# Placement of the GpSimd zero fill of the unused query-pack rows, between kernel start and the lead step

A Trainium2 kernel in raw Bass, reviewed for correctness before it was run.

## The reference

~~~python
import numpy as np
import jax
import jax.numpy as jnp
def _softmax(x, axis=-1):
    return jax.nn.softmax(x, axis=axis)
def _gelu(x):
    return jax.nn.gelu(x, approximate=True)
def _silu(x):
    return jax.nn.silu(x)
def _sigmoid(x):
    return jax.nn.sigmoid(x)
def _layernorm(x, axis=-1, eps=1e-05):
    m = jnp.mean(x, axis=axis, keepdims=True)
    v = jnp.var(x, axis=axis, keepdims=True)
    return (x - m) / jnp.sqrt(v + eps)
def _scatter_add(tgt, idx, src, axis=0):
    return tgt.at[idx].add(src)
def _segment_sum(src, seg, n):
    return jax.ops.segment_sum(src, seg, n)
kernel_name = 'mk_prb_d1_jaxref_r4_0bb327'
def setup_inputs(seed: int=0):
    np.random.seed(seed)
    _w = jnp.asarray
    def _L0_attn_setup():
        import jax, jax.numpy as jnp
        import numpy as np
        H = 16
        SEG = 512
        DIL = 8
        BLOCK_M = 64
        key = jax.random.key(seed)
        k1, k2, k3 = jax.random.split(key, 3)
        B, M, D = (2, 2048, 256)
        x = jax.random.normal(k1, (B, M, D), dtype=jnp.float32)
        Wqkv = jax.random.normal(k2, (3 * D, D), dtype=jnp.float32) * 0.02
        Wout = jax.random.normal(k3, (D, D), dtype=jnp.float32) * 0.02
        return {'x': x, 'Wqkv': Wqkv, 'Wout': Wout}
    _L0_attn_in = _L0_attn_setup()
    def _L0_ffn_setup():
        import jax, jax.numpy as jnp
        import numpy as np
        HIDDEN = 256
        INTER = 1024
        key = jax.random.key(seed)
        k1, k2, k3, k4, k5 = jax.random.split(key, 5)
        hidden_states = jax.random.normal(k1, (4, 512, HIDDEN), dtype=jnp.float32)
        W1 = jax.random.normal(k2, (HIDDEN, INTER), dtype=jnp.float32) * (1.0 / np.sqrt(HIDDEN))
        b1 = jax.random.normal(k3, (INTER,), dtype=jnp.float32) * 0.02
        W2 = jax.random.normal(k4, (INTER, HIDDEN), dtype=jnp.float32) * (1.0 / np.sqrt(INTER))
        b2 = jax.random.normal(k5, (HIDDEN,), dtype=jnp.float32) * 0.02
        return {'hidden_states': hidden_states, 'W1': W1, 'b1': b1, 'W2': W2, 'b2': b2}
    _L0_ffn_in = _L0_ffn_setup()
    _d = {'L0_attn_x': _L0_attn_in['x'], 'L0_attn_Wqkv': _L0_attn_in['Wqkv'], 'L0_attn_Wout': _L0_attn_in['Wout'], 'L0_ffn_W1': _L0_ffn_in['W1'], 'L0_ffn_b1': _L0_ffn_in['b1'], 'L0_ffn_W2': _L0_ffn_in['W2'], 'L0_ffn_b2': _L0_ffn_in['b2']}
    _x0 = _d['L0_attn_x']
    _d['L0_attn_x'] = jax.random.normal(jax.random.fold_in(jax.random.key(seed), 1), (16, 1024, 256), dtype=_x0.dtype)
    del _x0
    return _d
def reference(L0_attn_x, L0_attn_Wqkv, L0_attn_Wout, L0_ffn_W1, L0_ffn_b1, L0_ffn_W2, L0_ffn_b2):
    def _L0_attn_ref(x, Wqkv, Wout):
        import jax, jax.numpy as jnp
        import numpy as np
        H = 16
        SEG = 512
        DIL = 8
        BLOCK_M = 64
        B, M, D = x.shape
        hd = D // H
        scale = hd ** (-0.5)
        S = M // SEG
        Kn = SEG // DIL
        nb = SEG // BLOCK_M
        qkv = jnp.einsum('bmd,ed->bme', x, Wqkv).reshape(B, M, 3, H, hd)
        qkv = jnp.transpose(qkv, (2, 0, 3, 1, 4))
        q, k, v = (qkv[0] * scale, qkv[1], qkv[2])
        q4 = q.reshape(B, H, S, SEG, hd)
        k4 = k.reshape(B, H, S, SEG, hd)[:, :, :, ::DIL]
        v4 = v.reshape(B, H, S, SEG, hd)[:, :, :, ::DIL]
        scores = jnp.einsum('bhspd,bhskd->bhspk', q4, k4)
        scores = scores.reshape(B, H, S, nb, BLOCK_M, Kn)
        c = jnp.max(scores, axis=4, keepdims=True)
        w = jnp.exp(scores - c)
        den = jnp.sum(w, axis=-1) + 1e-10
        num = jnp.einsum('bhsnmk,bhskd->bhsnmd', w, v4)
        out = num / den[..., None]
        out = out.reshape(B, H, M, hd)
        out = jnp.transpose(out, (0, 2, 1, 3)).reshape(B, M, D)
        return jnp.einsum('bmd,ed->bme', out, Wout)
    def _L0_ffn_ref(hidden_states, W1, b1, W2, b2):
        import jax, jax.numpy as jnp
        import numpy as np
        HIDDEN = 256
        INTER = 1024
        h = jax.nn.relu(jnp.einsum('bsh,hi->bsi', hidden_states, W1) + b1)
        return jnp.einsum('bsi,ih->bsh', h, W2) + b2
    x = L0_attn_x
    xn = _layernorm(x, axis=-1)
    x = x + _L0_attn_ref(xn, L0_attn_Wqkv, L0_attn_Wout) + _L0_ffn_ref(xn, L0_ffn_W1, L0_ffn_b1, L0_ffn_W2, L0_ffn_b2)
    return x
_drawn_inputs = setup_inputs
def setup_inputs(seed=0):
    import zlib
    import numpy as np
    out = dict(_drawn_inputs(seed))
    spreads = {}
    factors = {'L0_attn_Wqkv': 5.357, 'L0_attn_Wout': 5.332, 'L0_ffn_b1': 4.93, 'L0_ffn_b2': 3.541}
    for name, (base, spread) in spreads.items():
        noise = np.random.default_rng([zlib.crc32(name.encode()), seed]).standard_normal(out[name].shape)
        drawn = base * np.exp(spread * noise) if base else spread * noise
        out[name] = jnp.asarray(drawn.astype(out[name].dtype))
    for name, factor in factors.items():
        out[name] = (out[name] * factor).astype(out[name].dtype)
    return out
~~~

## The kernel before

This version passed the check below.

Parts that the change does not touch are left out, as marked.

~~~python
from contextlib import ExitStack
import concourse.bass as bass
from concourse import mybir
F32 = mybir.dt.float32
F32R = mybir.dt.float32r
ALU = mybir.AluOpType
ACT = mybir.ActivationFunctionType
AX = mybir.AxisListType
P = 128
H = 16
HD = 16
SEG = 512
DIL = 8
BLOCK_M = 64
KEYS = SEG // DIL
T = SEG // P
NB = SEG // BLOCK_M
PB = P // NB
PAIRS = H // 2
PW = 2 * HD
PR = 3 * PW
QUADS = 2
D = H * HD
DH = D // P
EPS = 1e-5
GUARD = 1e-10
def ln_attention_ffn(nc, x, wq_t, wkv_t, wout_t, w1, b1, w2, b2, out):
    NSEG = x.shape[0] * x.shape[1] // SEG
    INTER = w1.shape[1]
    NH = INTER // P
    SCALE = float(HD) ** -0.5
    HBUF = 4
    LAG = 2
    EARLY = 5
    YB = 2
    PAIR_ORDER = [half * (PAIRS // 2) + j for j in range(PAIRS // 2) for half in range(DH)]
    Q_PACKED = 16 * 3
    K_PACKED = 16 * 3
# ... lines 39 to 43 left out
    with ExitStack() as ctx:
        def sb(name, shape, dt):
            return ctx.enter_context(nc.sbuf_tensor(name, shape, dt))
        def sem(name):
            return ctx.enter_context(nc.semaphore(name))
# ... lines 49 to 63 left out
        yt_dram = nc.dram_tensor("yt_dram", [P // PW, PW, P // PW, DH, T, PW], F32).ap()
# ... lines 65 to 71 left out
        xt_dram = nc.dram_tensor("xt_dram", [D // PW, PW, P // PW, P], F32).ap()
# ... lines 73 to 75 left out
        q_part = [sb(f"q_{n}", [P, DH, SEG], F32R) for n in ("hi", "lo")]
        q_pack = sb("q_pack", [P, PAIRS, SEG], F32R)
        kv = sb("kv", [P, 2 * D], F32)
        v = sb("v", [P, 2, PAIRS, PW], F32)
# ... lines 80 to 82 left out
        k_dram = nc.dram_tensor("k_dram", [2, PAIRS // 2, PW, DH * P], F32).ap()
# ... lines 84 to 89 left out
        den_dram = nc.dram_tensor("den_dram", [P // PW, 2, QUADS, SEG], F32).ap()
        rden_dram = nc.dram_tensor("rden_dram", [P // PW, 2, QUADS, SEG], F32).ap()
# ... lines 92 to 104 left out
        def bank(name):
            return ctx.enter_context(nc.psum_tensor(name, [P, SEG], F32))
        misc_banks = ctx.enter_context(nc.psum_tensor("misc", [P, 2, SEG], F32))
        misc = [misc_banks[:, i] for i in range(2)]
        h_bank = [bank(f"h_bank{i}") for i in range(2)]
        s_banks = ctx.enter_context(nc.psum_tensor("s_banks", [P, 2, SEG], F32))
# ... lines 111 to 170 left out
        k_packed = sem("k_packed")
        pack_zeroed = sem("pack_zeroed")
        v_ready = sem("v_ready")
        k_hi = sem("k_hi")
# ... lines 175 to 193 left out
        h_hi = sem("h_hi")
        h_lo = sem("h_lo")
        h_used = sem("h_used")
        y_psum = sem("y_psum")
# ... lines 198 to 209 left out
            return y_bank if isinstance(s, int) and s == -2 else h_bank
        def past(count):
            return max(count, 0) if isinstance(count, int) else count
        def iterations(eng, first_step, lead_step, step):
            def fixed(s):
                step(s, s % 2, s >= 0, 0 <= s + 1 < NSEG, s + 2 < NSEG, s + 3 < NSEG)
            first_step()
            lead_step()
            for s in range(2):
                fixed(s)
            with eng.Fori(1, NSEG // 2 - 2) as half:
                step(half * 2, 0, True, True, True, True)
                step(half * 2 + 1, 1, True, True, True, True)
            for s in range(NSEG - 4, NSEG):
                fixed(s)
        def tiles(s, par):
            return T if isinstance(s, int) and s == 0 else T + 1 - par
        def tile_steps(s, ffn):
            if isinstance(s, int) and s == -1:
                return {i: i for i in range(LAG, EARLY)}, {i: i - LAG for i in range(LAG, EARLY)}
            if isinstance(s, int) and s == 0:
                return {LAG + 1: EARLY + LAG}, {LAG + 2 * i: EARLY - LAG + i for i in range(NH - EARLY)}
            if not ffn:
                return {}, {}
            return {i: i for i in range(LAG, NH)}, {i: i - LAG for i in range(LAG, NH)}
        def tail_tiles(s, attention):
            if isinstance(s, int) and s < 0:
                return 0, [(0, 1), (EARLY, EARLY + 1)][s + 2]
            return s + 1, (0, 1) if attention else ()
        def w1_half(tile, half):
            return tile[:, :, half * (INTER // 2):(half + 1) * (INTER // 2)]
        def w2_half(tile, half):
            return tile[:, half * (NH // 2):(half + 1) * (NH // 2)]
        def f32(tile):
            return tile.bitcast(F32)
        def by_tensor(s):
            return isinstance(s, int) and s <= 0
        def later(s):
            return not (isinstance(s, int) and s == 0)
        def key_tiles(s):
            return (4, 6, 7) if isinstance(s, int) and s == 0 else (3, 5, 6)
        def by_rows(s):
            return isinstance(s, int) and s == NSEG - 1
        def block_order(tile):
            return tile.rearrange("p (i t n) -> p t i n", i=P // PW, t=T)
        def token_order(tile):
            return tile.rearrange("p (t i n) -> p t i n", i=P // PW, t=T)
        block = ctx.enter_context(nc.Block())
        @block.sync
        def _(sp):
            def load_x(seg, par):
                sp.dma_start(x_raw[:, par], x_rows[seg]).then_inc(x_loaded[par], 16)
            def load_keys(seg):
                sp.dma_start(x_keys[:], x_key_rows[bass.ds(seg * KEYS, P)]).then_inc(x_keys_loaded, 16)
            def first_step():
                load_keys(0)
                for half, loaded in enumerate((x_first_half, x_loaded[0])):
                    rows = slice(half * (T // 2), (half + 1) * (T // 2))
                    sp.dma_start(x_raw[:, 0, rows], x_rows[0][:, rows]).then_inc(loaded, 16)
                sp.dma_start(wkv_raw, wkv_t.rearrange("(c p) n -> p c n", p=P)).then_inc(wkv_loaded, 16)
                sp.dma_start(wq_raw, wq_t.rearrange("(c p) n -> p c n", p=P)).then_inc(wq_loaded, 16)
                load_x(1, 1)
                sp.dma_start(w1_raw, w1.rearrange("(c p) n -> p c n", p=P)).then_inc(w1_loaded, 16)
                sp.dma_start(w2_raw, w2.rearrange("(c p) n -> p c n", p=P)).then_inc(w2_loaded, 16)
                sp.dma_start(b1_cols[:], b1).then_inc(const_loaded, 16)
                sp.dma_start(b2_rows[:], b2.partition_broadcast(P)).then_inc(const_loaded, 16)
                wout_heads = wout_t.rearrange("(c j a d) n -> c a j d n", c=DH, a=2, d=HD)
                for c in range(DH):
                    for a in range(2):
                        sp.dma_start(wout_raw[a::2, c], wout_heads[c, a]).then_inc(wout_loaded, 16)
            def keys_to_dram(s):
                sp.wait_ge(k_hi, s + 3)
                sp.dma_start(k_dram[0].rearrange("j d n -> (j d) n"),
                             f32(k_part[0][:]).rearrange("p c n -> p (c n)")).then_inc(k_out, 16)
                sp.wait_ge(k_lo, s + 3)
                sp.dma_start(k_dram[1].rearrange("j d n -> (j d) n"),
                             f32(k_part[1][:]).rearrange("p c n -> p (c n)")).then_inc(k_out, 16)
            def pack_keys(s):
                sp.wait_ge(k_out, (s + 2) * 32)
                for r, part in enumerate((0, 0, 1)):
                    sp.dma_start(f32(k_pack[PW * r:PW * (r + 1)]).rearrange("d j c n -> d j (c n)"),
                                 k_dram[part].rearrange("j d n -> d j n")).then_inc(k_packed, 16)
            def pack(s, j):
                if j == 0:
                    sp.wait_ge(q_hi, (s + 3) * DH)
                    sp.wait_ge(q_lo, (s + 3) * DH)
                for r, part in enumerate((0, 1, 0)):
                    sp.dma_start(f32(q_pack[PW * r:PW * (r + 1), j::PAIRS // 2, :]),
                                 f32(q_part[part][PW * j:PW * (j + 1)])).then_inc(pair_packed[j], 16)
            def den_to_dram(s):
                sp.wait_ge(num_den_ready, (s + 1) * QUADS)
                for a in range(2):
                    sp.dma_start(den_dram[:, a], num_den[1 - a::PW, :, a]).then_inc(den_out, 16)
            def den_spread(s):
                sp.wait_ge(den_out, (s + 1) * 32)
                sp.dma_start(den[:], den_dram.rearrange("j a q (c n) -> (j a q c) n", c=P // H)).then_inc(den_in, 16)
                sp.dma_start(num_den[1::2, :, 0], num_den[1::2, :, 1]).then_inc(num_merged, 16)
            def rden_to_dram(s):
                sp.wait_ge(rden_ready, s + 1)
                sp.dma_start(rden_dram.rearrange("j a q (c n) -> (j a q c) n", c=P // H), rden[:]).then_inc(rden_out, 16)
            def rden_spread(s):
                sp.wait_ge(rden_out, (s + 1) * 16)
                for j in range(P // PW):
                    sp.dma_start(rden_rows[PW * j:PW * (j + 1)].rearrange("p q n -> p (q n)"),
                                 rden_dram[j].rearrange("a q n -> a (q n)").unsqueeze(0).to_broadcast([HD, 2, QUADS * SEG])
                                 ).then_inc(rden_rows_in, 16)
            def lead_step():
                sp.wait_ge(xn_ready, 1)
                load_x(2, 0)
                sp.wait_ge(xn_keys_ready, 2)
                load_keys(2)
                keys_to_dram(-1)
                pack_keys(-1)
                pack(-1, 0)
                den_to_dram(0)
                pack(-1, 1)
                den_spread(0)
                pack(-1, 2)
                pack(-1, 3)
            def blocks_to_dram(s):
                sp.wait_ge(z_ready, s)
                for i in range(P // PW):
                    sp.dma_start(xt_dram[:, :, i].rearrange("j c n -> c j n"),
                                 z[PW * i:PW * (i + 1)].rearrange("c j t n -> c j (t n)")).then_inc(xt_out, 16)
            def transposed_in(s):
                sp.wait_ge(xt_out, s * 64)
                sp.dma_start(xt_raw[:], xt_dram.rearrange("(a j) c i n -> (j c) a (i n)", a=DH)).then_inc(xt_in, 16)
            def load_again(s, par):
                sp.wait_ge(y_stored[par], (s - par) * 8)
                sp.dma_start(x_b2[:, par], x_rows[s]).then_inc(x_again[par], 16)
            def y_to_dram(s):
                sp.wait_ge(y_ready, (s + 1) * YB)
                for j in range(P // PW):
                    sp.dma_start(yt_dram[:, :, j].rearrange("i n a t c -> n i (a t c)"),
                                 y_blocks[PW * j:PW * (j + 1)].rearrange("n i a t c -> n i (a t c)")).then_inc(y_out, 16)
            def y_from_dram(s):
                sp.wait_ge(y_out, (s + 1) * 64)
                sp.dma_start(y_mem[:, 1], yt_dram.rearrange("i n j a t c -> (i n) (j a t c)")).then_inc(y_in, 16)
            def store(s, par):
                sp.wait_ge(y_added, (s + 1) * DH)
                sp.dma_start(out_rows[s], x_b2[:, par]).then_inc(y_stored[par], 16)
            def step(s, par, ffn, attention, norm, load):
                if norm and not by_tensor(s):
                    blocks_to_dram(s)
                if ffn:
                    rden_to_dram(s)
                if norm and not by_tensor(s):
                    transposed_in(s)
                if isinstance(s, int) and s == 0:
                    rden_spread(s)
                if load:
                    sp.wait_ge(xn_ready, s + 2)
                    load_x(s + 3, 1 - par)
                if load and par == 1:
                    sp.wait_ge(xn_keys_ready, s + 3)
                    load_keys(s + 3)
                if ffn and not (isinstance(s, int) and s == 0):
                    rden_spread(s)
                if ffn and later(s):
                    y_to_dram(s - 1)
                if norm:
                    keys_to_dram(s)
                if ffn and not by_rows(s):
                    load_again(s, par)
                if ffn and later(s):
                    y_from_dram(s - 1)
                if norm:
                    pack(s, 0)
                    pack_keys(s)
                    pack(s, 1)
                if attention:
                    den_to_dram(s + 1)
                if norm:
                    pack(s, 2)
                if attention:
                    den_spread(s + 1)
                if norm:
                    pack(s, 3)
                if ffn and later(s):
                    store(s - 1, 1 - par)
                if attention and not norm:
                    load_again(s + 1, 1 - par)
                if by_rows(s):
                    for t in (slice(0, 2), slice(2, 3)):
                        sp.wait_ge(y_ready, s * YB + t.start // 2 + 1)
                        sp.dma_start(out_rows[s][:, t], x_b2[:, par, t]).then_inc(y_stored[par], 16)
            iterations(sp, first_step, lead_step, step)
            sp.wait_ge(y_stored[0], 16 * (NSEG // 2))
            sp.wait_ge(y_stored[1], 16 * (NSEG // 2 + 2))
        @block.gpsimd
        def _(pool):
            pool.memset(minus_half[:], -0.5).then_inc(consts_made, 1)
            pool.memset(eps[:], EPS).then_inc(consts_made, 1)
            pool.memset(identity[:], 0.0).then_inc(identity_zero, 1)
            pool.wait_ge(identity_zero, 1)
            pool.affine_select(out=identity[:], in_=identity[:], compare_op=ALU.not_equal, fill=1.0,
                               base=0, pattern=[[-1, P]], channel_multiplier=1).then_inc(consts_made, 1)
            pool.wait_ge(consts_made, 3)
            pool.memset(f32(k_pack[PR:P]).rearrange("p j c n -> p (j c n)"), 0.0).then_inc(pack_zeroed, 1)
            pool.wait_ge(pack_zeroed, 1)
            pool.memset(f32(q_pack[PR:P]).rearrange("p n t -> p (n t)"), 0.0).then_inc(pack_zeroed, 1)
            pool.wait_ge(pack_zeroed, 2)
            def inverse_deviation(s, par):
                pool.wait_ge(stats_ready, s + 1)
                pool.wait_ge(xn_ready, past(s))
                pool.wait_ge(consts_made, 3)
                w = tiles(s, par)
                pool.tensor_tensor(var_eps[:, 0:w], mean_var[:, 0:w, 1], eps[:, 0:w], ALU.add).then_inc(var_ready, 1)
                pool.wait_ge(var_ready, s + 1)
                pool.tensor_tensor(rstd[:, 0:w], var_eps[:, 0:w], minus_half[:, 0:w],
                                   ALU.pow).then_inc(rstd_ready, 1)
            def hidden_lo(s, i):
                n = s * NH + i
                pool.wait_ge(h_ready, n + 1)
                pool.wait_ge(h_hi, n + 1)
                pool.wait_ge(h_used, past(n - HBUF + 1))
                pool.tensor_tensor(h_part[1][:, i % HBUF], h_full[:, i % HBUF], f32(h_part[0][:, i % HBUF]),
                                   ALU.subtract).then_inc(h_lo, 1)
            def attention_out(s, quad):
                pool.wait_ge(rden_rows_in, (s + 1) * 64)
                pool.wait_ge(num_merged, (s + 1) * 16)
                pool.wait_ge(att_hi, past((s - 1) * QUADS + quad + 1))
                pool.tensor_tensor(att[:, quad], num_den[:, quad, 0], rden_rows[:, quad], ALU.mult).then_inc(att_ready, 1)
            def attention_lo(s, quad, par):
                pool.wait_ge(att_ready, s * QUADS + quad + 1)
                pool.wait_ge(att_hi, s * QUADS + quad + 1)
                pool.tensor_tensor(att_part[1][:, quad], att[:, quad], f32(att_part[0][:, quad]),
                                   ALU.subtract).then_inc(att_lo, 1)
            def residual(s, par):
                if isinstance(s, int) and s == 0:
                    pool.wait_ge(const_loaded, 32)
                pool.wait_ge(x_again[par], (s - par) * 8 + 16)
                pool.tensor_tensor(x_b2[:, par], x_b2[:, par],
                                   b2_rows[:].unsqueeze(1).to_broadcast([P, T, D]), ALU.add).then_inc(x_b2_ready, 1)
            def step(s, par, ffn, attention, norm, load):
                first, _ = tile_steps(s, ffn)
                for i in range(LAG, NH):
                    if i in first:
                        hidden_lo(past(s), first[i])
                    if i == 2 and ffn and later(s):
                        residual(s - 1, 1 - par)
                    if i == 3 and by_rows(s):
                        residual(s, par)
                if attention and ffn:
                    for quad in range(QUADS):
                        attention_out(s, quad)
                    for quad in range(QUADS):
                        attention_lo(s, quad, par)
                segment, tail = tail_tiles(s, attention)
                for i in tail:
                    hidden_lo(segment, i)
                if load:
                    inverse_deviation(s + 3, 1 - par)
            def first_keys_deviation():
                pool.wait_ge(first_keys_stats, 1)
                pool.wait_ge(consts_made, 3)
                pool.tensor_tensor(var_eps[:, T:T + 1], mean_var[:, T:T + 1, 1], eps[:, T:T + 1],
                                   ALU.add).then_inc(first_keys_var, 1)
                pool.wait_ge(first_keys_var, 1)
                pool.tensor_tensor(rstd[:, T:T + 1], var_eps[:, T:T + 1], minus_half[:, T:T + 1],
                                   ALU.pow).then_inc(first_keys_rstd, 1)
                pool.wait_ge(first_keys_rstd, 1)
            def first_step():
                first_keys_deviation()
                inverse_deviation(0, 0)
                for half in range(2):
                    pool.wait_ge(w1_hi[half], 1)
                    if half == 1:
                        inverse_deviation(1, 1)
                        pool.wait_ge(xn_ready, 2)
                    pool.tensor_tensor(w1_half(w1s[1], half), w1_half(w1_raw, half), f32(w1_half(w1s[0], half)),
                                       ALU.subtract).then_inc(w1_lo[half], 1)
                pool.wait_ge(w2_hi[0], 1)
                pool.tensor_tensor(w2_half(w2s[1], 0), w2_half(w2_raw, 0), f32(w2_half(w2s[0], 0)),
                                   ALU.subtract).then_inc(w2_lo[0], 1)
            def lead_step():
                for i in range(4):
                    hidden_lo(0, i)
                hidden_lo(0, 4)
                inverse_deviation(2, 0)
                hidden_lo(0, EARLY)
                hidden_lo(0, EARLY + 1)
            iterations(pool, first_step, lead_step, step)
        @block.scalar
        def _(act):
            def weight_hi(raw, hi, loaded, count, done):
                act.wait_ge(loaded, count)
                act.copy(hi, raw).then_inc(done, 1)
            def hidden(s, i):
                n = s * NH + i
                if isinstance(n, int) and n == 0:
                    act.wait_ge(const_loaded, 32)
                act.wait_ge(h_psum, n + 1)
                act.wait_ge(h_lo, past(n - HBUF + 1))
                act.wait_ge(h_used, past(n - HBUF + 1))
                act.activation(h_part[0][:, i % HBUF], h_bank[i % 2][:], ACT.Relu,
                               bias=b1_cols[:, i:i + 1]).then_inc(h_hi, 1)
                act.activation(h_full[:, i % HBUF], h_bank[i % 2][:], ACT.Relu,
                               bias=b1_cols[:, i:i + 1]).then_inc(h_ready, 1)
            def exponential(s, n):
                pair = pair_order(s)[n]
                act.wait_ge(s_shifted, (s + 1) * PAIRS + n + 1)
                act.activation(w_exp[:, pair], w_exp[:, pair], ACT.Exp).then_inc(w_ready, 1)
            def attention_hi(s, quad, par):
                act.wait_ge(att_ready, s * QUADS + quad + 1)
                act.wait_ge(y_psum, past(s * YB))
                act.copy(att_part[0][:, quad], att[:, quad]).then_inc(att_hi, 1)
            def attention_drain(s, quad):
                n = (s + 1) * QUADS + quad + 1
                act.wait_ge(pv_psum, n)
                act.wait_ge(att_ready, past(n - QUADS))
                act.copy(num_den[:, quad], pv_banks[quad][:]).then_inc(num_den_ready, 1)
            def keys_hi(s):
                act.wait_ge(xkey_psum, s + 4)
                act.wait_ge(kv_psum, past(s + 2))
                act.copy(xkey[0][:].rearrange("p c k -> p (c k)"),
                         key_banks(s)[0][:, 0:DH * P]).then_inc(xkey_hi, 2)
            def transposed_hi(s, par):
                act.wait_ge(h_psum, past((s + 1) * NH))
                if not by_tensor(s):
                    act.wait_ge(xt_in, s * 16)
                for c in range(DH):
                    if by_tensor(s):
                        act.wait_ge(xt_psum, (s + 2) * DH + c + 1)
                        act.copy(xt[0][:, par, c], misc[c][:]).then_inc(xt_hi, 1)
                    else:
                        act.copy(token_order(xt[0][:, par, c]), block_order(xt_raw[:, c])).then_inc(xt_hi, 1)
            def queries_hi(s, m):
                act.wait_ge(q_psum, (s + 2) * DH + m + 1)
                act.copy(q_part[0][:, m], query_banks(s)[m][:]).then_inc(q_hi, 1)
            def pair_keys_hi(s, par):
                act.wait_ge(k_ready, s + 3)
                act.copy(k_part[0][:], k_full[:, par]).then_inc(k_hi, 1)
            def first_step():
                weight_hi(wkv_raw, wkv[0][:], wkv_loaded, 16, wkv_hi)
                keys_hi(-2)
                weight_hi(wq_raw, wq[0][:], wq_loaded, 16, wq_hi)
                transposed_hi(-2, 0)
                weight_hi(w1_half(w1_raw, 0), w1_half(w1s[0], 0), w1_loaded, 16, w1_hi[0])
                weight_hi(w1_half(w1_raw, 1), w1_half(w1s[0], 1), w1_loaded, 16, w1_hi[1])
                queries_hi(-2, 0)
                weight_hi(w2_half(w2_raw, 0), w2_half(w2s[0], 0), w2_loaded, 16, w2_hi[0])
                pair_keys_hi(-2, 0)
                queries_hi(-2, 1)
                weight_hi(w2_half(w2_raw, 1), w2_half(w2s[0], 1), w2_loaded, 16, w2_hi[1])
            def lead_step():
                hidden(0, 0)
                hidden(0, 1)
                exponential(-1, 0)
                hidden(0, 2)
                exponential(-1, 1)
                hidden(0, 3)
                exponential(-1, 2)
                exponential(-1, 3)
                transposed_hi(-1, 1)
                exponential(-1, 4)
                exponential(-1, 5)
                act.wait_ge(s_psum, PAIRS)
                pair_keys_hi(-1, 1)
                hidden(0, 4)
                weight_hi(wout_raw, wout[0][:], wout_loaded, 64, wout_hi)
                exponential(-1, 6)
                exponential(-1, 7)
                for m in range(DH):
                    queries_hi(-1, m)
                attention_drain(-1, 0)
                attention_drain(-1, 1)
                hidden(0, EARLY)
                hidden(0, EARLY + 1)
            def step(s, par, ffn, attention, norm, load):
                first, _ = tile_steps(s, ffn)
                for i in range(LAG, NH - 1):
                    if i == key_tiles(s)[0] and norm and par == 0:
                        keys_hi(s)
                    if attention:
                        exponential(s, i - LAG)
                    if i in first:
                        hidden(past(s), first[i])
                    if i == 5 and not attention:
                        for quad in range(QUADS):
                            attention_hi(s, quad, par)
                if norm:
                    pair_keys_hi(s, par)
                    transposed_hi(s, par)
                if NH - 1 in first:
                    hidden(s, NH - 1)
                if attention:
                    exponential(s, PAIRS - 3)
                if attention:
                    exponential(s, PAIRS - 2)
                if attention:
                    exponential(s, PAIRS - 1)
                if norm:
                    for m in range(DH):
                        queries_hi(s, m)
                if attention and ffn:
                    for quad in range(QUADS):
                        attention_hi(s, quad, par)
                if attention:
                    attention_drain(s, 0)
                segment, tail = tail_tiles(s, attention)
                if attention and not norm:
                    attention_drain(s, 1)
                for i in tail:
                    hidden(segment, i)
                if norm:
                    attention_drain(s, 1)
                if ffn and not attention:
                    act.wait_ge(y_ready, s * YB + 3)
                    act.dma_start(out_rows[s][:, 3], x_b2[:, par, 3]).then_inc(y_stored[par], 16)
            iterations(act, first_step, lead_step, step)
        @block.vector
        def _(dve):
            def weight_lo(raw, hi, lo, hi_made, done):
                dve.wait_ge(hi_made, 1)
                dve.tensor_tensor(lo[:], raw, f32(hi[:]), ALU.subtract).then_inc(done, 1)
            dve.memset(k_mask_t[:], 0.0).then_inc(masks_zero, 1)
            dve.memset(v[:].rearrange("p s n d -> p (s n d)"), 1.0).then_inc(masks_zero, 1)
            dve.wait_ge(masks_zero, 2)
            for b in range(2):
                rows = slice(b * KEYS, (b + 1) * KEYS)
                dve.memset(k_mask_t[rows].rearrange("p (a b d) -> p a b d", b=2, d=HD)[:, :, b, :],
                           SCALE).then_inc(masks_made, 1)
            dve.wait_ge(k_mask_psum, 1)
            dve.tensor_copy(k_mask[:], s_bank[1][:, 0:P]).then_inc(masks_made, 1)
            def stats_of(s):
                return stats_second if isinstance(s, int) and s == 1 else stats
            def statistics(s, par):
                dve.wait_ge(x_loaded[par], (s - par) * 8 + 16)
                for t in range(T):
                    op = dve.bn_stats(stats_of(s)[:, t], x_raw[:, par, t])
                if par == 0:
                    dve.wait_ge(x_keys_loaded, s * 8 + 16)
                    op = dve.bn_stats(stats[:, T], x_keys[:])
                op.then_inc(stats_part, 1)
            def mean_variance(s, par):
                for t in range(tiles(s, par)):
                    op = dve.bn_aggr(mean_var[:, t], stats_of(s)[:, t])
                op.then_inc(stats_ready, 1)
            def statistics_done(s):
                dve.wait_ge(stats_part, s + 1)
                dve.wait_ge(var_ready, past(s))
            def normalise_keys(s):
                dve.wait_ge(stats_ready, s + 1)
                dve.wait_ge(rstd_ready, s + 1)
                dve.wait_ge(xkey_psum, past(s))
                keys_normalised()
            def keys_normalised():
                dve.tensor_scalar(xn_keys[:], x_keys[:], mean_var[:, T, 0:1], rstd[:, T:T + 1],
                                  ALU.subtract, ALU.mult).then_inc(xn_keys_ready, 2)
            def keys_lo(s):
                dve.wait_ge(xkey_hi, s + 4)
                dve.tensor_tensor(xkey[1][:].rearrange("p c k -> p (c k)"), key_banks(s)[0][:, 0:DH * P],
                                  f32(xkey[0][:]).rearrange("p c k -> p (c k)"),
                                  ALU.subtract).then_inc(xkey_lo, 2)
            def drain_kv(s):
                dve.wait_ge(kv_psum, s + 4)
                dve.tensor_copy(kv[:], key_banks(s)[1][:]).then_inc(kv_ready, 2)
            def mask_k(s):
                dve.wait_ge(kt_psum, s + 4)
                kt = key_banks(s)[0][:, 0:DH * P].rearrange("p (c s k) -> p c s k", c=DH, s=2)
                for seg in range(2):
                    dve.tensor_tensor(k_full[:, seg].rearrange("p c (a k) -> p c a k", a=2),
                                      kt[:, :, seg].unsqueeze(2).to_broadcast([P, DH, 2, KEYS]),
                                      k_mask[:].rearrange("p (a k) -> p a k", a=2).unsqueeze(1).to_broadcast(
                                          [P, DH, 2, KEYS]), ALU.mult).then_inc(k_ready, 1)
            def normalise(s, par):
                dve.wait_ge(stats_ready, s + 1)
                dve.wait_ge(rstd_ready, s + 1)
                if isinstance(s, int) and s <= 3:
                    dve.wait_ge(xt_psum, s * DH)
                else:
                    dve.wait_ge(z_ready, s - 3)
                for t in range(T):
                    op = dve.tensor_scalar(xn[:, t], x_raw[:, par, t], mean_var[:, t, 0:1], rstd[:, t:t + 1],
                                           ALU.subtract, ALU.mult)
                    if isinstance(s, int) and s == 0 and t < T - 1:
                        op.then_inc(xn_part, 1)
                op.then_inc(xn_ready, 1)
# ... lines 689 to 858 left out
        def _(pe):
# ... lines 860 to 878 left out
            def second_product(s, i, parts=(0, 1), last=False):
# ... lines 880 to 884 left out
                if 0 in parts:
                    pe.wait_ge(h_hi, n + 1)
                    pe.wait_ge(h_lo, n + 1)
                for b in parts:
                    if i == 0:
# ... lines 890 to 921 left out
            def scores(s, n):
# ... lines 923 to 929 left out
                if isinstance(s, int) and s == 0 and n == 0:
                    pe.wait_ge(pack_zeroed, 2)
                pe.matmul(s_bank[n % 2], k_pack[:, pair % (PAIRS // 2), pair // (PAIRS // 2)], q_pack[:, pair], start=True,
                          stop=True).then_inc(s_psum, 1)
            def first_scores(group, queries_made, shifted):
# ... lines 935 to 1102 left out
def kernel(L0_attn_x, L0_attn_Wqkv, L0_attn_Wout, L0_ffn_W1, L0_ffn_b1, L0_ffn_W2, L0_ffn_b2):
# ... lines 1104 to 1119 left out
    args = [nc.dram_tensor(name, a.shape, mybir.dt.from_np(a.dtype), kind="ExternalInput").ap()
            for name, a in arrays.items()]
    out = nc.dram_tensor("out", arrays["x"].shape, F32, kind="ExternalOutput").ap()
# ... lines 1123 to 1126 left out
~~~

## The change

The packed score matmul contracts over all 128 partitions, but only 96 hold the hi/lo query parts, so partitions 96 to 127 of `q_pack` must be zeroed once. The change takes that long memset out of GpSimd's start-up path, so that the first layernorm deviations and weight remainders begin sooner. It runs instead in `lead_step` after four hidden-tile remainders, where the packed queries are not yet needed. The existing `pack_zeroed` semaphore still tells TensorE when both pack buffers are ready.

~~~diff
--- before.py
+++ after.py
@@ -406,10 +406,8 @@
                                base=0, pattern=[[-1, P]], channel_multiplier=1).then_inc(consts_made, 1)
             pool.wait_ge(consts_made, 3)
             pool.memset(f32(k_pack[PR:P]).rearrange("p j c n -> p (j c n)"), 0.0).then_inc(pack_zeroed, 1)
             pool.wait_ge(pack_zeroed, 1)
-            pool.memset(f32(q_pack[PR:P]).rearrange("p n t -> p (n t)"), 0.0).then_inc(pack_zeroed, 1)
-            pool.wait_ge(pack_zeroed, 2)
             def inverse_deviation(s, par):
                 pool.wait_ge(stats_ready, s + 1)
                 pool.wait_ge(xn_ready, past(s))
                 pool.wait_ge(consts_made, 3)
@@ -484,8 +482,11 @@
                                    ALU.subtract).then_inc(w2_lo[0], 1)
             def lead_step():
                 for i in range(4):
                     hidden_lo(0, i)
+                pool.wait_ge(h_lo, 4)
+                pool.memset(f32(q_pack[PR:P]).rearrange("p n t -> p (n t)"), 0.0).then_inc(pack_zeroed, 1)
+                pool.wait_ge(pack_zeroed, 2)
                 hidden_lo(0, 4)
                 inverse_deviation(2, 0)
                 hidden_lo(0, EARLY)
                 hidden_lo(0, EARLY + 1)
~~~

## The check

The check is the build for the chip, then a run in the instruction-level simulator with its race detector on. The run must end, and the outputs must be finite and agree with the reference within bounds. The ways it can end:

A. it passes
B. a data race: two accesses to the same memory (SBUF, PSUM or DRAM) that nothing orders, a PSUM bank conflict among them
C. a semaphore race: a wait that different increments can meet, or an increment or clear that is not ordered with a wait and can change what the wait sees
D. deadlock or hang: instructions wait on each other for ever, whether the build finds the cycle, the simulator stops, or the run times out
E. NaN or inf turns up in an output or on the way
F. wrong values: finite, but they differ from the reference by more than the check allows
G. a read of memory that was never written or still holds another tile's data, or an access out of bounds
H. the build refuses the kernel: no space, an operand or instruction that the hardware rules do not allow, or a check of the builder such as low-precision accumulation
I. the chip stops the program with an error

## The review, before the run

**Who touches the moved bytes.** The memset covers `q_pack[PR:P]`, with PR = 3 * 32 = 96, so partitions 96 to 127. The other visible writers are the DMAs in `pack`, at `q_pack[PW * r:PW * (r + 1), j::PAIRS // 2, :]` with r = 0..2, which is partitions 0 to 95. The visible reader is the matmul in `scores`, which takes `q_pack[:, pair]` over all 128 partitions.

**Read before write.** The first packed read must follow the memset.
- `pack(-1, j)` is the earliest pack. It waits for `q_hi` at (−1+3)*2 = 4, so it carries segment 1. `k_dram` is also first written in `keys_to_dram(-1)`.
- Segment 0 is therefore never packed. `first_scores` must serve it from the unpacked parts, which fits `act.wait_ge(s_psum, PAIRS)` standing before `pair_keys_hi(-1, 1)`.
- `exponential(s, n)` works on segment s+1, so the first packed call is `scores(0, 0)`. That call carries `pe.wait_ge(pack_zeroed, 2)`, and later scores follow in TensorE order.
- The old placement could have hidden a missing wait behind transitive ordering. The new one depends on this line alone, and the line is there.

**Counts on `pack_zeroed`.** The `k_pack` memset adds 1 and GpSimd waits for 1. The `q_pack` memset adds 1 and GpSimd waits for 2. The total is 2, both increments come from one engine, and a wait separates them. TensorE's wait for 2 can only be met by both. No visible waiter expects 2 earlier.

**Count on `h_lo`.** `pool.wait_ge(h_lo, 4)` follows `hidden_lo(0, 0..3)`, which makes exactly four increments from GpSimd itself. The fifth is issued after the memset, so the wait means that those four finished. It cannot be unsatisfiable.

**Deadlock.** This deserves the most suspicion, since TensorE now waits for something later in GpSimd's stream.
- The memset needs `hidden_lo(0, 3)`, which needs `h_ready` and `h_hi` at 4. Its `h_used` bound is past(0) = 0.
- ScalarE reaches `hidden(0, 3)` after `exponential(-1, 1)`; that needs only segment 0 scores. `hidden(0, 3)` itself needs `h_psum` at 4.
- `scores(0, 0)` already needs the `pack(-1, ...)` data. That needs `queries_hi(-1, m)`, which ScalarE issues after `hidden(0, 4)`. TensorE must therefore have produced five hidden tiles before packed scores could run at all.
- The new edge asks for four tiles, which is weaker than the old dependency, so no cycle is added.
- `hidden_lo(0, 4)` now sits behind the memset, but the memset waits for nothing that depends on tile 4. `hidden(0, 4)` on ScalarE waits for `h_lo` only at 1, beside `h_psum` at 5 and `h_used` at 1.

**Overlap with the pack DMAs.** The memset is no longer ordered against `pack(-1, 0)`, since ScalarE's path proves only `h_lo` at 3. The partitions are disjoint. The three DMAs of one `pack` call are already mutually unordered on disjoint partitions of the same columns, and that passes the detector.

**Aliasing.** `w1_raw`, `w2_raw` and the other raw names look like views on storage declared in lines not shown. Their loads in `first_step` on the sync queue have no wait. Had any covered `q_pack[96:128]`, the earlier version's start-up memset would have raced with it, and that version passed. A later-written view of `q_pack` remains the least visible risk; no shown line suggests one.

**Start-up path.** `first_keys_deviation` and `inverse_deviation` run sooner, but each wait they need is explicit (`first_keys_stats`, `consts_made`, `stats_ready`, `xn_ready`). None used `pack_zeroed`. `inverse_deviation(2, 0)` moves later and keeps its own waits.

**Loops, shapes and numerics.** `lead_step` runs once outside `Fori`, so no trip adds a second increment. The operand, dtype view and start partition are unchanged. Rows 96 to 127 of both packs are zero, so the products are unchanged. GpSimd writes only SBUF here.

**Least trust:** the unseen TensorE order around `first_scores` and `scores`. The packing counts leave segment 1 as the first possible packed read.

Chances: A 94%, B 2%, C 0.5%, D 1.5%, E 0.3%, F 0.4%, G 1%, H 0.2%, I 0.1%.

Forecast: A

## The result

The version passed the check. It also gave the right result on a Trainium2 chip.

## An earlier try

An earlier version of this change failed with a data race:

~~~text
RaceCondition: Serialization hazard (Pool instruction with Q7 core 0 writing SBUF partitions 96-111 then Pool instruction with Q7 core 6 writing SBUF partitions 96-111): the earlier instruction is Pool instruction #10 and engine Pool is only synchronized with Pool instructions through #9 when the current instruction issues; two Q7 cores both reading, or both writing, the same 16 SBUF partitions at the same time can corrupt data and hang the Pool engine (seen on trn2 hardware). Make the Pool engine wait for the earlier instruction's completion before it issues the current one.
Earlier instruction:
I-541 :  PL Memset wait:S[consts_made]>=3 out=[dt.float32@k_pack_set+98304:[[1024, 32], [1, 1024]]] mode=Const constant=0  update:S[pack_zeroed]++1
Current instruction:
I-544 :  PL TensorTensor wait:S[consts_made]>=3 out=[dt.float32@var_eps_set+4:[[5, 128], [1, 1]]] in=[dt.float32@mean_var_set+9:[[10, 128], [2, 1]], dt.float32@eps_set+4:[[5, 128], [1, 1]]] op=AluOpType.add  update:S[first_keys_var]++1
~~~

From that version to this one:

~~~diff
--- before.py
+++ after.py
@@ -400,18 +400,19 @@
         def _(pool):
             pool.memset(minus_half[:], -0.5).then_inc(consts_made, 1)
             pool.memset(eps[:], EPS).then_inc(consts_made, 1)
             pool.memset(identity[:], 0.0).then_inc(identity_zero, 1)
             pool.wait_ge(identity_zero, 1)
             pool.affine_select(out=identity[:], in_=identity[:], compare_op=ALU.not_equal, fill=1.0,
                                base=0, pattern=[[-1, P]], channel_multiplier=1).then_inc(consts_made, 1)
             pool.wait_ge(consts_made, 3)
             pool.memset(f32(k_pack[PR:P]).rearrange("p j c n -> p (j c n)"), 0.0).then_inc(pack_zeroed, 1)
+            pool.wait_ge(pack_zeroed, 1)
             def inverse_deviation(s, par):
                 pool.wait_ge(stats_ready, s + 1)
                 pool.wait_ge(xn_ready, past(s))
                 pool.wait_ge(consts_made, 3)
                 w = tiles(s, par)
                 pool.tensor_tensor(var_eps[:, 0:w], mean_var[:, 0:w, 1], eps[:, 0:w], ALU.add).then_inc(var_ready, 1)
                 pool.wait_ge(var_ready, s + 1)
                 pool.tensor_tensor(rstd[:, 0:w], var_eps[:, 0:w], minus_half[:, 0:w],
                                    ALU.pow).then_inc(rstd_ready, 1)
~~~

## Which parts matter

Each of these was run through the same check:

- the change without its part at lines 410 to 411 (from `pool.memset(f32(q_pack[PR:P]).rearrange("p n t -> p (n t)"), 0.0).then`) of the kernel before: failed with a data race ("RaceCondition: Serialization hazard (Pool instruction with Q7 core 0 writing SBUF partitions 96-111 then Pool instruction with Q7 core 6 writing SBUF partitions 96-111): the earlier instruction is Pool instruction #25 and engine Pool is only synchronized with Pool instructions through #24 when the current instruction issues; two Q7 cores both reading, or both writing, the same 16 SBUF partitions at the same time can corrupt data and hang the Pool engine (seen on trn2 hardware). Make the Pool engine wait for the earlier instruction's completion before it ")
- the change without its part at lines 488 to 488 (from `hidden_lo(0, 4)`) of the kernel before: deadlocked ("DeadlockException: Deadlock detected! / simulate(): machine quiescent with 12 timeline(s) still parked — deadlock: /   core 0 I-1185: parked on SemWait { wait: SyncWait { sync_type: semaphore, id: 171, ant_name: Some("s_shifted"), wait_mode: sem_ge_imm, wait_value: Some(9), wait_reg: None }, receive_overhead_ns: 8 }")

## Why

**What the change must keep.** The fill of `q_pack[PR:P]` covers partitions 96 to 127. It must finish before the first packed score matmul. It must also not run beside another Pool instruction that uses those partitions through a different Q7 core.

**Pool against Pool, after the first fill.** The earlier try had no wait after the `k_pack` memset and failed. Its message puts Q7 core 0 of that memset and Q7 core 6 of the next full-height instruction on partitions 96-111. The two write different tensors, `k_pack_set` and `var_eps_set`, so byte overlap is not the test. The retained `pool.wait_ge(pack_zeroed, 1)` orders that memset before the add in `first_keys_deviation`.

**Pool against Pool, after the moved fill.** Leaving out only the deletion at lines 410 to 411 keeps the old memset and adds a second one.
- By the time Pool reaches `lead_step`, the two start-up fills have already brought `pack_zeroed` to 2.
- The later `pool.wait_ge(pack_zeroed, 2)` is therefore met before the new memset ends, and `hidden_lo(0, 4)` follows unguarded.
- The message names Pool instruction #25. Take the `k_pack` memset as #10, as in the earlier try. The old `q_pack` memset is then #11, the two `first_keys_deviation` operations #12 and #13, and `inverse_deviation(0, 0)` #14 and #15. The first `w1_lo` is #16, `inverse_deviation(1, 1)` #17 and #18, the second `w1_lo` #19 and `w2_lo` #20. The four `hidden_lo` calls are #21 to #24, and the new memset is #25.

In the passing version only one fill precedes it, so 2 can come only from the moved memset.

**Pool against Pool, before the moved fill.** `pool.wait_ge(h_lo, 4)` matches the four increments of `hidden_lo(0, 0..3)`. The same message says that Pool was synchronized through #24, which by this count is `hidden_lo(0, 3)`. By the same rule, dropping this wait would leave that subtract unordered with the memset; this was not run.

**Fill before the packed read.** TensorE holds at `pe.wait_ge(pack_zeroed, 2)` in `scores` for s = 0, n = 0. Leaving out the added lines in front of `hidden_lo(0, 4)` removes the fill altogether, so `pack_zeroed` stops at 1.
- In code order the holder is TensorE's `scores(0, 0)`, in front of its first packed matmul.
- Among the lines shown, the waiter that fits is ScalarE's `exponential(0, 0)`, after all of its `lead_step`. Its wait is (0 + 1) * 8 + 0 + 1 = 9, the printed `s_shifted` value.
- The exponential waits for a shift that needs the score, and the score waits for an increment that nobody makes.

The printed line does not name the engine and does not show TensorE's own wait. The link through VectorE is in lines not shown.

**No new cycle.** The memset needs four hidden tiles. `pack(-1, 0)` needs `q_hi` from `queries_hi(-1, m)`, which ScalarE issues after `hidden(0, 4)`. The packed score therefore already depended on a fifth tile.

**Memset beside the pack DMAs.** `pack` writes `q_pack[PW * r:PW * (r + 1), ...]` for r = 0 to 2, partitions 0 to 95. The fill writes 96 to 127, and the race detector accepted the pair.

**Not settled.** No timing is shown, so whether start-up became faster is open. Whether unfilled rows would have given NaN was not run, because the semaphore stops the kernel first.

## On a chip

A simulator pass alone leaves open whether the chip behaves as the detector's model says. Here the same version also gave the right result on a Trainium2 chip, which is a stated result and says nothing about speed. That the Pool hazard exists on silicon rests on the tool message, which says it was seen on trn2 hardware.

## The review in hindsight

The forecast was right. The steps that carried it were the trace of the first packed read to `scores(0, 0)` with its `pe.wait_ge(pack_zeroed, 2)`, and the argument that needing four hidden tiles is weaker than the existing need for five.

There is a real flaw. Of the start-up operations the review says "each wait they need is explicit" and "None used `pack_zeroed`". The first of them, the add in `first_keys_deviation`, does need Pool's earlier wait, `pool.wait_ge(pack_zeroed, 1)`; without it the earlier try failed at the `k_pack` memset and this add. Likewise `pool.wait_ge(h_lo, 4)` was checked only for its count and for being satisfiable, and `pool.wait_ge(pack_zeroed, 2)` on Pool only as a count. The review did not consider that Pool instructions on different tensors can need ordering among themselves, and it did not ask why Pool waits for its own memset.

The code gave a hint: the kernel before followed each memset on partitions 96 to 127 with a wait on its own semaphore, although no Pool instruction shown reads `k_pack` or `q_pack`. The review names no data race that dropping one of these waits would cause.

## What to carry to other kernels

When a GpSimd instruction is moved to where it and a neighbouring Pool instruction would have two different Q7 cores both reading, or both writing, the same 16 partitions, check that it has a wait or an explicit drain on both sides at its new place: one for the Pool work that now stands before it, and one for its own completion before the next Pool instruction, even if the tensors differ. The Trainium skill (GPSIMD Engine Reference) says that completion does not hold back the next Pool instruction; the runs add that two Q7 cores writing the same 16 partitions, with no wait between the two instructions, are refused even without shared bytes. Recount the semaphore whenever such an instruction is moved or doubled: one increment too many let the guard pass early and gave a race, and one too few left the kernel hanging.
